# A change to a kernel

A Trainium2 kernel in Tile for eight cores. Each change is traced through the code before it is run; then its result is given, and at the end why.

## The inputs

From the reference program:

~~~python
kernel_name = 'mk_macaron_d1_jaxref_r8_386d3d'
_drawn_inputs = setup_float32
def setup_float32(seed: int=0):
    np.random.seed(seed)
    _w = jnp.asarray
    def _L0_attn_setup():
        import jax, jax.numpy as jnp
        import numpy as np
        HEADS = 16
        DIM_HEADS = 64
        NUM_BUCKETS = 32
        MAX_DISTANCE = 128
        def _relative_position_bucket(rel_pos, num_buckets=NUM_BUCKETS, max_distance=MAX_DISTANCE):
            n = jnp.maximum(-rel_pos, 0)
            max_exact = num_buckets // 2
            is_small = n < max_exact
            nf = jnp.maximum(n, 1).astype(jnp.float32)
            val_if_large = max_exact + (jnp.log(nf / max_exact) / np.log(max_distance / max_exact) * (num_buckets - max_exact)).astype(jnp.int32)
            val_if_large = jnp.minimum(val_if_large, num_buckets - 1)
            return jnp.where(is_small, n, val_if_large)
        key = jax.random.key(0)
        ks = jax.random.split(key, 6)
        B, N, D = (2, 256, 128)
        inner = HEADS * DIM_HEADS
        x = jax.random.normal(ks[0], (B, N, D), dtype=jnp.float32)
        Wq = jax.random.normal(ks[1], (D, inner), dtype=jnp.float32) * 0.02
        Wkv = jax.random.normal(ks[2], (D, 2 * DIM_HEADS), dtype=jnp.float32) * 0.02
        Wout = jax.random.normal(ks[3], (inner, D), dtype=jnp.float32) * 0.02
        bout = jnp.zeros((D,), dtype=jnp.float32)
        rel_emb = jax.random.normal(ks[4], (NUM_BUCKETS, HEADS), dtype=jnp.float32) * 0.02
        return {'x': x, 'Wq': Wq, 'Wkv': Wkv, 'Wout': Wout, 'bout': bout, 'rel_emb': rel_emb}
    _L0_attn_in = _L0_attn_setup()
    def _L0_ffn_setup():
        import jax, jax.numpy as jnp
        import numpy as np
        E = 8
        K = 2
        D = 128
        key = jax.random.key(0)
        k0, k1, k2, k3 = jax.random.split(key, 4)
        x = jax.random.normal(k0, (2, 256, D), dtype=jnp.float32)
        gate_w = jax.random.normal(k1, (D, E), dtype=jnp.float32) * 0.02
        fc_w = jax.random.normal(k2, (E, D, 4 * D), dtype=jnp.float32) * 0.02
        proj_w = jax.random.normal(k3, (E, 4 * D, D), dtype=jnp.float32) * 0.02
        return {'x': x, 'gate_w': gate_w, 'fc_w': fc_w, 'proj_w': proj_w}
    _L0_ffn_in = _L0_ffn_setup()
    _d = {'L0_attn_x': _L0_attn_in['x'], 'L0_attn_Wq': _L0_attn_in['Wq'], 'L0_attn_Wkv': _L0_attn_in['Wkv'], 'L0_attn_Wout': _L0_attn_in['Wout'], 'L0_attn_bout': _L0_attn_in['bout'], 'L0_attn_rel_emb': _L0_attn_in['rel_emb'], 'L0_ffn_gate_w': _L0_ffn_in['gate_w'], 'L0_ffn_fc_w': _L0_ffn_in['fc_w'], 'L0_ffn_proj_w': _L0_ffn_in['proj_w']}
    _x0 = _d['L0_attn_x']
    _d['L0_attn_x'] = jax.random.normal(jax.random.fold_in(jax.random.key(0), 1), (8, 512, 128), dtype=_x0.dtype)
    del _x0
    return _d
def setup_float32(seed=0):
    import zlib
    import numpy as np
    out = dict(_drawn_inputs(seed))
    spreads = {'L0_attn_bout': (0.0, 0.1)}
    factors = {'L0_attn_Wq': 8.0, 'L0_attn_Wkv': 3.43, 'L0_attn_Wout': 3.478, 'L0_attn_rel_emb': 8.0}
    for name, (base, spread) in spreads.items():
        noise = np.random.default_rng([zlib.crc32(name.encode()), seed]).standard_normal(out[name].shape)
        drawn = base * np.exp(spread * noise) if base else spread * noise
        out[name] = jnp.asarray(drawn.astype(out[name].dtype))
    for name, factor in factors.items():
        out[name] = (out[name] * factor).astype(out[name].dtype)
    return out
def setup_inputs():
    return {k: jnp.asarray(v).astype(jnp.bfloat16) for k, v in setup_float32(0).items()}
~~~

## The kernel

This version passes the check below. Parts that the changes do not touch are left out, as marked.

~~~python
import numpy as np
import ml_dtypes
import concourse.bass as bass
import concourse.tile as tile
from concourse import mybir
F32 = mybir.dt.float32
BF = mybir.dt.bfloat16
ACTF = mybir.ActivationFunctionType
ALU = mybir.AluOpType
AX = mybir.AxisListType
P = 128
NH = 16
E = 8
EPS = 1e-5
CAP = 64
# ... lines 16 to 39 left out
class Plan:
# ... lines 41 to 47 left out
    def op(self, eng, fn, reads=(), writes=(), alloc=(), rel=0):
        t = Task()
        t.rel, t.grp = rel, self.grp
        t.eng, t.fn, t.idx = eng, fn, len(self.tasks)
        t.deps = {d for k in reads for d in self.writers[k]}
        t.succ, t.pools, t.keys = [], list(alloc), set(reads) | set(writes)
        for d in t.deps:
            self.tasks[d].succ.append(t.idx)
        for k in writes:
            self.writers.setdefault(k, []).append(t.idx)
        for k in t.keys:
            self.users.setdefault(k, []).append(t.idx)
        self.tasks.append(t)
        return t
    def order(self):
# ... lines 63 to 68 left out
        slots = {p: [0.0] * n for p, n in self.pools.items()}
# ... lines 70 to 72 left out
        while left:
            best = None
            for e in "PAVGS":
# ... lines 76 to 99 left out
                key = (st + (t.eng[e] if len(t.eng) > 1 else 0), -t.prio)
# ... lines 101 to 116 left out
        return sorted(out, key=lambda t: (t.start, t.idx))
def kernel(tc, ins, outs):
# ... lines 119 to 128 left out
    with tc.sbuf_pool(name="const", bufs=1) as cp, tc.psum_pool(name="big", bufs=2) as pbig, \
# ... lines 130 to 134 left out
        ENG = {"V": nc.vector, "G": nc.gpsimd}
        ps = {}
        def sb(name, shape, dt=F32):
            return cp.tile(shape, dt, name=name)
        def psum(key, shape, dt=F32):
            pool, tag = {"big": (pbig, "big"), "y": (py, "y"), "misc": (pm, "misc")}[key[0]]
            ps[key[1]] = pool.tile(shape, dt, name=tag, tag=tag)
            return ps[key[1]]
        def copy(e, dst, src):
            if e == "A":
                nc.scalar.copy(dst, src)
            else:
                ENG[e].tensor_copy(dst, src)
        xs = sb("xs", [P, 4, P], BF)
        gws = sb("gws", [P, E], BF)
# ... lines 150 to 160 left out
        lb = sb("lb", [P, E])
        wg = sb("wg", [P, 9, 2, E])
        l1 = [sb("l1_%d" % i, [P, E]) for i in range(4)]
        bos = sb("bos", [P, P], BF)
        wz = sb("wz", [P, 512], BF)
        ident = sb("ident", [P, P], BF)
        tri = sb("tri", [P, P], BF)
        ioi = sb("ioi", [P, CAP], mybir.dt.int32)
        iota = sb("iota", [P, CAP, E], BF)
# ... lines 170 to 173 left out
        rcs = sb("rcs", [P, 4, NH])
        cnt = sb("cnt", [P, 4])
        ones = sb("ones", [P, 1])
        masks = sb("masks", [P, 4, 2, E], BF)
        slots = sb("slots", [P, 4, 2, E], BF)
# ... lines 179 to 231 left out
        arrive("bos", 15500)
        def warm(nm, n, after=(), cols=256, rel=0):
            for i in range(n):
                def f(e, i=i):
                    if i == 0:
                        psum(("big", nm), [P, 512])
                    nc.tensor.matmul(ps[nm][:, 0:cols], wz[:, 0:P], wz[:, 0:cols], start=True, stop=True)
                op({"P": cols / (1.2 if nm == "warm" else 1.95)}, f, list(after) if i == 0 else [nm], [nm], [("big", nm)] if i == 0 else (), rel=rel)
        PL.grp = -1
        warm("warm", 25, rel=600)
        PL.grp = 7
# ... lines 243 to 254 stand in the diff
            nc.scalar.activation(vts[:, 0:256], ps["vps"][:, 0:256], ACTF.Exp, scale=8.0)
        op({"A": 264}, f, ["vps", "exp0"], ["vts"])
        def f(e):
            nc.scalar.copy(vy[:], ps["vps"][:, 128:256])
        op({"A": 160}, f, ["vps"], ["vy"])
        def f(e):
            nc.sync.dma_start(out=vt_d[:, :], in_=vts[:])
            vta = vt_d[:, :]
            for q4 in range(2):
                for g in range(2):
                    src = bass.AP(vta.tensor, vta.offset + (q4 * 8 + g) * 384, [[1, P], [768, 4], [1, 256]])
                    nc.sync.dma_start(out=ebr[:, q4, g, :, :], in_=src)
        op({"S": 4500}, f, ["vts"], ["ebr"], rel=13500)
        table(ACTF.Gelu, ["vts"], "gl")
        gc, gm = sb("gc", [P, E]), sb("gm", [P, E])
        gcs = sb("gcs", [P, 2, E], BF)
        avg = sb("avg", [P, P], BF)
# ... lines 272 to 278 stand in the diff
        PL.grp = 1
        def f(e):
            nc.vector.scalar_tensor_tensor(gc[:], gm[:], 1.0 / P, gws[:], ALU.mult, ALU.add)
            nc.vector.tensor_copy(gcs[:, 0, :], gc[:])
            nc.vector.tensor_tensor(gcs[:, 1, :], gc[:], gcs[:, 0, :], ALU.subtract)
        op({"V": 480}, f, ["gms"], ["gcs"], rel=8000)
        PL.grp = 10
        def f(e):
            for g in range(2):
                nc.gpsimd.tensor_copy(wkk[:, g, :], wks[:, 0, :])
        op({"G": 400}, f, ["wks"], ["wkk"])
        def f(e):
            nc.gpsimd.tensor_copy(wvg[:, 0:64], wks[:, 1, :])
            nc.gpsimd.tensor_copy(wvg[:, 64:], gws[:])
        op({"G": 400}, f, ["wks", "gws"], ["wvg"])
        PL.grp = 0
        def f(e):
            m = psum(("misc", "woT"), [P, 8, P], BF)
            for c in range(8):
                nc.tensor.transpose(m[:, c, :], wos[:, c, 0:P], ident[:])
        op({"P": 530}, f, ["wos"], ["woT"], [("misc", "woT")])
        def f(e):
            copy(e, woT[:], ps["woT"][:])
        op({"V": 598, "A": 904}, f, ["woT"], ["woTs"])
        def f(e):
            m = psum(("misc", "wog"), [P, 9, 2, E])
# ... lines 305 to 317 stand in the diff
        def layernorm(nm, src, skey, split):
            st, mv, rs = sb(nm + "st", [P, 2, 6]), sb(nm + "mv", [P, 2, 2]), sb(nm + "rs", [P, 2])
            xn = sb(nm + "xn", [P, 2, P], BF)
            for t in range(2):
                def f(e, t=t):
                    nc.vector.bn_stats(st[:, t, :], src[t])
                op({"V": 202}, f, [skey[t]], [nm + "st%d" % t])
                def f(e, t=t):
                    nc.vector.bn_aggr(mv[:, t, :], st[:, t, :])
                op({"V": 75}, f, [nm + "st%d" % t], [nm + "mv%d" % t])
            for ts in ((0,), (1,)) if split else ((0, 1),):
                sl = slice(ts[0], ts[-1] + 1)
# ... lines 330 to 340 stand in the diff
            for t in range(2):
                def f(e, t=t):
                    if t == 0:
                        psum(("misc", nm + "T"), [P, 256], BF)
                    nc.tensor.transpose(ps[nm + "T"][:, t * P:(t + 1) * P], xn[t], ident[:])
                op({"P": 66}, f, [keys[t]] + ([nm + "T"] if t else []), [nm + "T"], [("misc", nm + "T")] if t == 0 else ())
            def f(e):
                copy(e, xnT[:], ps[nm + "T"][:])
            op({"V": 198, "A": 264}, f, [nm + "T"], [nm + "xnT"])
            return xnT
        class FFN:
            def __init__(self, idx, tiles, src, skey, second, last, gate_key):
                self.idx, self.tiles, self.both, self.skey, self.second, self.last = idx, tiles, src, skey, second, last
# ... lines 354 to 357 left out
                self.cw = sb(nm + "cw", [P, 4, 2, P], BF)
# ... lines 359 to 363 left out
                self.z, self.ms, self.w = sb(nm + "z", [P, 2, E]), sb(nm + "ms", [P, 2]), sb(nm + "w", [P, 2, E], BF)
            def route(self, ts, l, lkey, rs, xn):
                nm, idx, n = self.nm, self.idx, len(ts)
                sl = slice(ts[0], ts[-1] + 1)
                sf = "".join(map(str, ts))
                m8, z, ms, w = self.m8, self.z, self.ms, self.w
                mask, slot = masks[:, idx, sl, :], slots[:, idx, sl, :]
                def f(e):
                    for i, t in enumerate(ts):
                        nc.vector.max(m8[:, t, :], l()[:, i, :])
                op({"V": 73 * n}, f, [lkey], [nm + "m8" + sf])
                def f(e):
                    nc.vector.tensor_tensor(mask, l(), m8[:, sl, 1:2].broadcast_to([P, n, E]), ALU.is_ge)
                op({"V": 85}, f, [lkey, nm + "m8" + sf], [nm + "mask" + sf, nm + "masks"])
# ... lines 378 to 402 stand in the diff
                def f(e):
                    nc.vector.scalar_tensor_tensor(z[:, sl, :], self.l[:, sl, :], 2.0, ms[:, sl].unsqueeze(2).broadcast_to([P, n, E]), ALU.mult, ALU.subtract)
                op({"V": 85}, f, [nm + "lc" + sf, nm + "ms" + sf], [nm + "zr" + sf])
                def f(e):
                    ENG[e].tensor_tensor(z[:, sl, :], z[:, sl, :], rs[:, sl].unsqueeze(2).broadcast_to([P, n, E]), ALU.mult)
                op({"V": 85, "G": 180}, f, [nm + "zr" + sf] + [nm + "rs%d" % t for t in ts], [nm + "z" + sf])
                def f(e):
                    nc.scalar.activation(z[:, sl, :], z[:, sl, :], ACTF.Tanh, scale=0.5)
                op({"A": 107}, f, [nm + "z" + sf, self.gate_key], [nm + "th" + sf])
                def f(e):
                    ENG[e].tensor_scalar(w[:, sl, :], z[:, sl, :], 1.0, 0.25, ALU.add, ALU.mult)
                op({"V": 77, "G": 180}, f, [nm + "th" + sf], [nm + "w" + sf])
                for t in ts:
                    def f(e, t=t):
                        dst = (self.gt[t][:] if t == 0 else self.gt[t][:, :, ::-1, :]).rearrange("p k j s -> p s k j")
                        g_ = self.G[t][:].rearrange("p s (k j) -> p s k j", j=2)
                        w_ = w[:, t, :].rearrange("p (k j) -> p k j", j=2).unsqueeze(1).broadcast_to([P, CAP, 4, 2])
                        ENG[e].tensor_tensor(dst, g_, w_, ALU.mult)
                    op({"G": 2261, "V": 600}, f, [nm + "w" + sf, nm + "G%d" % t], [nm + "gw%d" % t])
            def front(self, order=(0, 1)):
                nm = self.nm
                if not self.second:
                    xn, rs, self.mv = layernorm(nm, self.src, self.skey, False)
                    xnT = transposed(nm, self.src, self.skey)
                    def f(e):
                        lg = psum(("misc", nm + "lg"), [P, 2, E])
                        for t in range(2):
                            nc.tensor.matmul(lg[:, t, :], xnT[:, t * P:(t + 1) * P], gws[:], start=True, stop=True)
                    op({"P": 40}, f, [nm + "xnT", "gws"], [nm + "lg"], [("misc", nm + "lg")])
                    for t in range(2):
                        def f(e, t=t):
                            nc.vector.scalar_tensor_tensor(self.l[:, t, :], gm[:], self.mv[:, t, 0:1], ps[nm + "lg"][:, t, :], ALU.mult, ALU.add)
                        op({"V": 138}, f, [nm + "lg", nm + "mv%d" % t, "gms"], [nm + "lc01"])
                    self.route((0, 1), lambda: self.l[:], nm + "lc01", rs, xn)
                else:
                    xn, rs, _ = layernorm(nm, self.src, self.skey, True)
                    for t in order:
                        ib = self.tiles[t]
                        def f(e, t=t, ib=ib):
                            nc.vector.tensor_tensor(self.l[:, t, :], ps["v%dop" % ib][:, P:], l1[ib][:], ALU.add)
                        op({"V": 77}, f, ["v%dop" % ib, "l1_%d" % ib], [nm + "lc%d" % t])
                        self.route((t,), lambda t=t: self.l[:, t:t + 1, :], nm + "lc%d" % t, rs, xn)
                        if self.last:
                            def f(e, t=t):
                                for u in range(2):
                                    nc.sync.dma_start(out=resb[t * 64:(t + 1) * 64, u, :], in_=self.src[t][u::2, :])
                            op({"S": 1400}, f, [self.skey[t]], [nm + "res"])
                def f(e):
                    ct = psum(("misc", nm + "ct"), [P, 4, 2, P], BF)
                    for k in range(4):
                        for t in range(2):
                            nc.tensor.transpose(ct[:, k, t, :], self.gt[t][:, k, :, :].rearrange("p j s -> p (j s)"), ident[:])
                op({"P": 530}, f, [nm + "gw0", nm + "gw1"], [nm + "ct"], [("misc", nm + "ct")])
                def f(e):
                    copy(e, self.cw[:], ps[nm + "ct"][:])
                op({"V": 598, "A": 904}, f, [nm + "ct"], [nm + "cw"])
            def combine(self, o, ks):
                if self.last:
                    for k in ks:
                        for t in range(2):
                            for u in range(2):
# ... lines 464 to 473 stand in the diff
                for k in range(4):
                    def f(e, k=k):
                        hps = psum(("big", nm + "h%d" % k), [P, 2, 4, P])
                        for j in range(2):
                            for c in range(4):
                                nc.tensor.matmul(hps[:, j, c, :], fcs[:, 2 * k + j, c::4],
                                                 xg[k // 2][:, k % 2, 2 * j:2 * j + 2, :], start=True, stop=True)
                    op({"P": 530}, f, [nm + "xg%d" % (k // 2), "fc%d" % k], [nm + "h%d" % k], [("big", nm + "h%d" % k)])
                    def f(e, k=k):
                        nc.scalar.activation(self.hT[k][:], ps[nm + "h%d" % k][:], ACTF.Gelu)
                    op({"A": 904}, f, [nm + "h%d" % k, table], [nm + "hT%d" % k, nm + "gelus"])
                    def f(e, k=k):
                        y = psum(("y", nm + "y%d" % k), [P, 2, P])
                        for j in range(2):
                            for c in range(4):
                                nc.tensor.matmul(y[:, j, :], self.hT[k][:, j, c, :], pjs[:, 2 * k + j, c, :], start=(c == 0), stop=(c == 3))
                    op({"P": 530}, f, [nm + "hT%d" % k, "pj%d" % k], [nm + "y%d" % k], [("y", nm + "y%d" % k)])
                    for h in range(2 if self.last else 1):
                        def f(e, k=k, h=h):
                            if not self.last:
                                copy(e, self.ys[k][:], ps[nm + "y%d" % k][:])
                                return
                            y = ps[nm + "y%d" % k][h * 64:(h + 1) * 64, :, :]
                            copy(e, self.ys[k][h * 64:(h + 1) * 64, :, :], y if h == 0 else y[:, ::-1, :])
                        op({"V": 331, "A": 264}, f, [nm + "y%d" % k], [nm + "ys%d" % k])
                pool = "misc" if split else "y"
                for ks in [(0, 1, 2, 3)] if not split else [(0, 1), (2,), (3,)]:
                    def f(e, ks=ks):
                        if ks[0] == 0:
# ... lines 503 to 515 stand in the diff
                        nc.vector.tensor_tensor(half[:], ps[nm + "o0"][:], self.both, ALU.add)
                    op({"V": 331}, f, [nm + "o0"], [nm + "half"])
                    def f(e):
                        nc.vector.tensor_tensor(dst, ps[nm + "o1"][:], half[:], ALU.add)
                    op({"V": 331}, f, [nm + "o1", nm + "half"], dkey)
        qT = [sb("qT%d" % i, [P, 8, 256], BF) for i in range(2)]
        kT = [sb("kT%d" % i, [P, 256], BF) for i in range(2)]
        def qkv(hf):
            nm = "a%d" % hf
            src, skey = x1[2 * hf:2 * hf + 2], ["x1_%d" % (2 * hf + t) for t in range(2)]
            xn, rs, _ = layernorm(nm, src, skey, False)
            xnT = transposed(nm, xn, [nm + "xn0", nm + "xn1"])
            def f(e):
                kp = psum(("misc", nm + "kp"), [P, 256])
                nc.tensor.matmul(kp[:], wkk[:].rearrange("p a b -> p (a b)"), xnT[:], start=True, stop=True)
            op({"P": 131}, f, [nm + "xnT", "wkk"], [nm + "kp"], [("misc", nm + "kp")])
            def f(e):
                copy(e, kT[hf][:], ps[nm + "kp"][:])
            op({"V": 331, "A": 264}, f, [nm + "kp"], [nm + "k"])
            for h4 in range(4):
                def f(e, h4=h4):
                    qp = psum(("misc", nm + "qp%d" % h4), [P, 2, 256])
                    for k in range(2):
                        hp = h4 * 2 + k
                        nc.tensor.matmul(qp[:, k, :], wqs[:, hp * P:(hp + 1) * P], xnT[:], start=True, stop=True)
                op({"P": 263}, f, [nm + "xnT", "wqs"], [nm + "qp%d" % h4], [("misc", nm + "qp%d" % h4)])
                def f(e, h4=h4):
                    copy(e, qT[hf][:, h4 * 2:h4 * 2 + 2, :], ps[nm + "qp%d" % h4][:])
                op({"V": 598, "A": 478}, f, [nm + "qp%d" % h4], [nm + "q%d" % (h4 // 2)])
            def f(e):
                vp = psum(("misc", nm + "vp"), [P, 2, 64 + E])
                for t in range(2):
                    nc.tensor.matmul(vp[:, t, :], xnT[:, t * P:(t + 1) * P], wvg[:], start=True, stop=True)
            op({"P": 70}, f, [nm + "xnT", "wvg"], [nm + "vp"], [("misc", nm + "vp")])
# ... lines 550 to 560 stand in the diff
            for t in range(2):
                def f(e, t=t):
                    nc.gpsimd.tensor_tensor(xb[2 * hf + t][:], src[t], bos[:], ALU.add)
                op({"G": 381}, f, [skey[t], "bos"], ["xb%d" % (2 * hf + t)])
        pts = {}
        def scores(ib):
            hf, isl = ib // 2, slice((ib % 2) * P, (ib % 2 + 1) * P)
            for q4 in range(2):
                for jb in range(ib + 1):
                    nm = "s%d%d%d" % (ib, jb, q4)
                    pt = pts[ib, jb, q4] = ptp.tile([P, 2, 4, P], BF, name=nm + "p")
                    delta = ib - jb
                    def f(e, jb=jb, q4=q4, nm=nm):
                        sp = psum(("big", nm), [P, 2, 4, P])
# ... lines 575 to 581 stand in the diff
                    if delta <= 1:
                        for g in range(2):
                            def f(e, pt=pt, q4=q4, delta=delta, g=g):
                                fac = ebr[:, q4, g, :, ((1 - delta) * P):((2 - delta) * P)][:, :, ::-1]
                                ENG[e].tensor_tensor(pt[:, g, :, :], pt[:, g, :, :], fac, ALU.mult)
                            op({"V": 335, "G": 1130} if ib == 0 or g == 0 else {"G": 1130}, f, [nm + "e", "ebr"], ["p%d%d%d" % (ib, q4, g)])
                    else:
                        op({"A": 0}, lambda e: None, [nm + "e"], ["p%d%d%d" % (ib, q4, g) for g in range(2)])
        def av(ib):
            at = sb("at%d" % ib, [P, NH, 64], BF)
            aT = sb("aT%d" % ib, [P, 8, P], BF)
            nm = "v%d" % ib
            for q4 in range(2):
                for g in range(2):
                    def f(e, q4=q4, g=g):
                        ov = psum(("y", nm + "o%d%d" % (q4, g)), [P, 4, 65])
# ... lines 598 to 604 stand in the diff
                        h0 = 8 * q4 + g
                        nc.vector.reciprocal(rcs[:, ib, h0:h0 + 7:2].unsqueeze(2), ov[:, :, 64:65])
                    op({"V": 90}, f, [nm + "o%d%d" % (q4, g)], [nm + "rc%d%d" % (q4, g), "sums"])
                    def f(e, q4=q4, g=g):
                        ov = ps[nm + "o%d%d" % (q4, g)]
                        h0 = 8 * q4 + g
                        rc = rcs[:, ib, h0:h0 + 7:2].unsqueeze(2)
                        nc.vector.tensor_tensor(at[:, h0:h0 + 7:2, :], ov[:, :, 0:64], rc.broadcast_to([P, 4, 64]), ALU.mult)
                    op({"V": 335}, f, [nm + "o%d%d" % (q4, g), nm + "rc%d%d" % (q4, g)], [nm + "at%d" % q4])
                def f(e, q4=q4):
                    tp = psum(("misc", nm + "t%d" % q4), [P, 4, P], BF)
                    atf = at[:].rearrange("p h d -> p (h d)")
# ... lines 617 to 623 stand in the diff
            def f(e):
                o = psum(("misc", nm + "op"), [P, P + E])
                for c in range(8):
                    nc.tensor.matmul(o[:], aT[:, c, :], wos[:, c, :], start=(c == 0), stop=(c == 7))
            op({"P": 560}, f, [nm + "aT", "wogs"], [nm + "op"], [("misc", nm + "op")])
            def f(e):
                nc.vector.tensor_tensor(x2[ib], ps[nm + "op"][:, 0:P], xb[ib][:], ALU.add)
            op({"V": 202}, f, [nm + "op", "xb%d" % ib], ["x2_%d" % ib])
# ... lines 632 to 649 left out
        for i, ib in enumerate((1, 3, 2, 0)):
# ... lines 651 to 665 left out
        PL.grp = 9
        bad = sb("bad", [1, 1], mybir.dt.int32)
        tots = sb("tots", [1, 1])
        def count(dst, src, lo, hi, nm, shape):
            ok = sb(nm, shape)
            nc.vector.tensor_scalar(ok[:], src, lo, None, ALU.is_ge)
            nc.vector.scalar_tensor_tensor(ok[:], src, hi, ok[:], ALU.is_le, ALU.mult, accum_out=dst)
        tops = sb("tops", [P, 2])
# ... lines 674 to 686 stand in the diff
        op({"V": 320}, f, ["f%dslots" % i for i in range(4)], ["cnt"])
# ... lines 688 to 698 stand in the diff
            def tp(pool, shape, dt=F32, nm="sf"):
                cnt_[0] += 1
                return pool.tile(shape, dt, name="%s%d" % (nm, cnt_[0]), tag=nm)
            def misc(shape, dt=F32):
                return pm.tile(shape, dt, name="misc", tag="misc")
            with tc.sbuf_pool(name="safe", bufs=1) as q1, tc.sbuf_pool(name="safe2", bufs=2) as q2:
                e8 = tp(q1, [P, E], nm="e8")
                e8i = tp(q1, [P, E], mybir.dt.int32, nm="e8i")
                nc.gpsimd.iota(e8i[:], pattern=[[-1, E]], base=E, channel_multiplier=0)
                V.tensor_copy(e8[:], e8i[:])
                def norm(src):
                    st, mv, rs = tp(q2, [P, 6], nm="st"), tp(q2, [P, 2], nm="mv"), tp(q2, [P, 1], nm="rs")
# ... lines 711 to 714 left out
                    xn = tp(q2, [P, P], BF, nm="xn")
                    V.tensor_scalar(xn[:], src, mv[:, 0:1], rs[:], ALU.subtract, ALU.mult)
                    return xn
                def transpose(dst, src, dt=BF):
                    m = misc([P, P], dt)
                    T.transpose(m[:], src, ident[:])
                    V.tensor_copy(dst, m[:])
# ... lines 722 to 728 left out
                def ffn(src, dst):
                    xn = norm(src)
# ... lines 731 to 748 left out
                        hp = pbig.tile([P, 4, P], F32, name="big", tag="big")
# ... lines 750 to 757 left out
                dist, lb = tp(q1, [32, 640], BF, nm="dist"), tp(q1, [16, 640], nm="lb")
# ... lines 759 to 770 left out
                for t in range(4):
                    sl = slice((t % 2) * P, (t % 2 + 1) * P)
                    xn = norm(res[t][:])
# ... lines 774 to 785 left out
                for t in range(4):
                    n = P * (t + 1)
                    sl = slice((t % 2) * P, (t % 2 + 1) * P)
                    at = tp(q2, [P, NH, 64], BF, nm="at")
                    for h in range(NH):
# ... lines 791 to 793 left out
                        sp = pbig.tile([P, 512], F32, name="big", tag="big")
                        rows = slice((h % 2) * 64, (h % 2 + 1) * 64)
# ... lines 796 to 831 left out
        one = PL.order()
# ... lines 833 to 845 left out
        with tc.collective(replica_groups=[list(range(8))], shared_outs=[every[0][:], every[1][:]], sems=2) as cc:
            for hf in range(2):
                cc.remote_dma_broadcast_einops(every[hf][:], x3[hf][:].rearrange("p t d -> p (t d)"), remote_sem=cc.sems[hf], repeat="R p f -> S p R f")
            for hf in range(2):
                cc.wait_inc(cc.sems[hf], 16, acquire=[every[hf][:]])
                for t, ib in enumerate(pairs[hf]):
                    dst = out[:, ib * P:(ib + 1) * P, :]
# ... lines 853 to 856 left out
~~~

## The check

Each version is built for the chip and then run in the instruction-level simulator with its race detector on. The run must end, and the outputs must be finite and agree with the reference within bounds. A version can fail by a data race, a semaphore race, a deadlock, NaN or inf, wrong values, a read of memory that it has not written, or a refusal by the build. The simulator fills memory that was never written with NaN and refuses most reads of bytes that still belong to an earlier tile. Tile gives a tile its slot at its first write; tiles of one tag take their slots in the order in which the code first writes them, while other ready work may be reordered; a deadlock over slots is found when the kernel is built.

## Change 1, to the kernel above

~~~diff
--- before.py
+++ after.py
@@ -243,12 +243,12 @@
         def f(e):
             vps = psum(("misc", "vps"), [16, 384])
             nc.tensor.matmul(vps[:], embs[:], ohs[:], start=True, stop=True)
-        op({"P": 200}, f, ["const"], ["vps"], [("misc", "vps")])
+        op({"P": 390}, f, ["const"], ["vps"], [("misc", "vps")])
         vy = sb("vy", [16, 128])
         def table(func, after, key):
             def f(e):
                 nc.scalar.activation(gl[:], cmh[0:16, 0:1], func)
-            op({"A": 1400}, f, after, [key], rel=900)
+            op({"A": 1380}, f, after, [key], rel=900)
         PL.grp = 10
         table(ACTF.Exp, [], "exp0")
         def f(e):
@@ -272,7 +272,7 @@
         def f(e):
             m = psum(("misc", "gm"), [P, E])
             nc.tensor.matmul(m[:], avg[:], gws[:], start=True, stop=True)
-        op({"P": 60}, f, ["gws"], ["gm"], [("misc", "gm")])
+        op({"P": 10}, f, ["gws"], ["gm"], [("misc", "gm")])
         def f(e):
             nc.vector.tensor_copy(gm[:], ps["gm"][:])
         op({"V": 73}, f, ["gm"], ["gms"])
@@ -305,13 +305,13 @@
             for c in range(9):
                 lhsT = woT[:, c, :] if c < 8 else boc[:].broadcast_to([P, P])
                 nc.tensor.matmul(m[:, c, :, :].rearrange("p i e -> p (i e)"), lhsT, gcs[:].rearrange("p i e -> p (i e)"), start=True, stop=True)
-        op({"P": 350}, f, ["woTs", "gcs", "bos"], ["wog"], [("misc", "wog")])
+        op({"P": 317}, f, ["woTs", "gcs", "bos"], ["wog"], [("misc", "wog")])
         def f(e):
             nc.vector.tensor_copy(wg[:], ps["wog"][:])
-        op({"V": 210}, f, ["wog"], ["wgs"])
+        op({"V": 215}, f, ["wog"], ["wgs"])
         def f(e):
             ENG[e].tensor_tensor(wos[:, :, P:], wg[:, 0:8, 0, :], wg[:, 0:8, 1, :], ALU.add)
-        op({"V": 130, "G": 300}, f, ["wgs"], ["wogs"])
+        op({"V": 135, "G": 300}, f, ["wgs"], ["wogs"])
         def f(e):
             ENG[e].tensor_tensor(lb[:], wg[:, 8, 0, :], wg[:, 8, 1, :], ALU.add)
         op({"V": 77, "G": 180}, f, ["wgs"], ["lb"])
@@ -330,11 +330,11 @@
                 def f(e, sl=sl, n=len(ts)):
                     nc.gpsimd.tensor_scalar(rs[:, sl], mv[:, sl, 1], EPS, None, ALU.add)
                     nc.gpsimd.tensor_tensor(rs[:, sl], rs[:, sl], cmh[:, 0:n], ALU.pow)
-                op({"G": 930}, f, [nm + "mv%d" % t for t in ts], [nm + "rs%d" % t for t in ts])
+                op({"G": 942 if len(ts) == 2 else 781}, f, [nm + "mv%d" % t for t in ts], [nm + "rs%d" % t for t in ts])
             for t in range(2):
                 def f(e, t=t):
                     ENG[e].tensor_scalar(xn[:, t, :], src[t], mv[:, t, 0:1], rs[:, t:t + 1], ALU.subtract, ALU.mult)
-                op({"V": 250, "G": 400}, f, [nm + "rs%d" % t], [nm + "xn%d" % t])
+                op({"V": 250, "G": 763}, f, [nm + "rs%d" % t], [nm + "xn%d" % t])
             return [xn[:, t, :] for t in range(2)], rs, mv
         def transposed(nm, xn, keys):
             xnT = sb(nm + "xnT", [P, 256], BF)
@@ -378,25 +378,27 @@
                 def f(e):
                     cu = psum(("misc", nm + "cu" + sf), [P, n, E])
                     nc.tensor.matmul(cu[:].rearrange("p t e -> p (t e)"), tri[:], mask.rearrange("p t e -> p (t e)"), start=True, stop=True)
-                op({"P": 60}, f, [nm + "mask" + sf], [nm + "cu" + sf], [("misc", nm + "cu" + sf)])
+                op({"P": 10}, f, [nm + "mask" + sf], [nm + "cu" + sf], [("misc", nm + "cu" + sf)])
                 def f(e):
                     nc.vector.tensor_tensor(slot, ps[nm + "cu" + sf][:], mask, ALU.mult)
                 op({"V": 85}, f, [nm + "cu" + sf], [nm + "slot" + sf, nm + "slots"])
                 for t in ts:
                     def f(e, t=t):
-                        ENG[e].tensor_tensor(self.G[t][:], iota[:], slots[:, idx, t, :].unsqueeze(1).broadcast_to([P, CAP, E]), ALU.is_equal)
-                    op({"V": 335, "G": 1107}, f, [nm + "slot" + sf], [nm + "G%d" % t])
-                def f(e):
-                    gp = psum(("big" if n == 2 else "misc", nm + "gp" + sf), [P, n, CAP, E])
-                    for i, t in enumerate(ts):
-                        nc.tensor.matmul(gp[:, i, :, :], xn[t], self.G[t][:], start=True, stop=True)
-                op({"P": 270 * n}, f, [nm + k + "%d" % t for k in ("G", "xn") for t in ts], [nm + "gp" + sf], [("big" if n == 2 else "misc", nm + "gp" + sf)])
+                        nc.vector.tensor_tensor(self.G[t][:], iota[:], slots[:, idx, t, :].unsqueeze(1).broadcast_to([P, CAP, E]), ALU.is_equal)
+                    op({"V": 335}, f, [nm + "slot" + sf], [nm + "G%d" % t])
+                for i, t in enumerate(ts):
+                    gk = nm + "gp%d" % t
+                    pool = "misc" if n == 1 else ('y', 'y')[idx]
+                    def f(e, t=t, gk=gk, pool=pool):
+                        gp = psum((pool, gk), [P, CAP, E])
+                        nc.tensor.matmul(gp[:], xn[t], self.G[t][:], start=True, stop=True)
+                    op({"P": 270}, f, [nm + "G%d" % t, nm + "xn%d" % t], [gk], [(pool, gk)])
                 for kh in range(2):
                     for i, t in enumerate(ts):
-                        def f(e, t=t, i=i, kh=kh):
+                        def f(e, t=t, kh=kh):
                             dst = self.xg[kh][:, :, 0::3, :] if t == 0 else self.xg[kh][:, :, 1:3, :]
-                            copy(e, dst, ps[nm + "gp" + sf][:, i, :, 4 * kh:4 * kh + 4].rearrange("p s (k j) -> p k j s", j=2))
-                        op({"V": 331, "A": 264}, f, [nm + "gp" + sf], [nm + "xg%d" % kh])
+                            copy(e, dst, ps[nm + "gp%d" % t][:, :, 4 * kh:4 * kh + 4].rearrange("p s (k j) -> p k j s", j=2))
+                        op({"V": 331, "A": 264}, f, [nm + "gp%d" % t], [nm + "xg%d" % kh])
                 def f(e):
                     nc.vector.tensor_reduce(ms[:, sl], m8[:, sl, 0:2], AX.X, ALU.add)
                 op({"V": 73}, f, [nm + "m8" + sf], [nm + "ms" + sf])
@@ -464,10 +466,13 @@
                                 nc.tensor.matmul(o[u][t * 64:(t + 1) * 64, :], self.cw[:, k, t, u::2], self.ys[k][:, t, :], start=(k == 0), stop=(k == 3))
                 else:
                     for t in range(2):
+                        for u in range(2 if not self.second else 0):
+                            rows = slice(u * 64, (u + 1) * 64)
+                            nc.tensor.matmul(o[u][:, t, :], ident[rows, :], self.both[rows, t, :], start=True, stop=False)
                         for k in ks:
                             for u in range(2):
                                 rows = slice(u * 64, (u + 1) * 64)
-                                nc.tensor.matmul(o[u][:, t, :], self.cw[rows, k, t, :], self.ys[k][rows, t ^ u, :], start=(k == 0), stop=(k == 3))
+                                nc.tensor.matmul(o[u][:, t, :], self.cw[rows, k, t, :], self.ys[k][rows, t ^ u, :], start=(k == 0 and self.second), stop=(k == 3))
             def back(self, table, dst, dkey, split=False):
                 nm, xg = self.nm, self.xg
                 o = []
@@ -503,13 +508,18 @@
                             for t in range(2):
                                 o.append(psum((pool, nm + "o%d" % t), [P, P] if self.last else [P, 2, P]))
                         self.combine(o, ks)
-                    op({"P": len(ks) * (270 if self.last else 140)}, f, [nm + "ys%d" % k for k in ks] + [nm + "cw"] + ([nm + "o0", nm + "o1"] if ks[0] else []),
+                    op({"P": len(ks) * 132 + (0 if self.second else 132)}, f, [nm + "ys%d" % k for k in ks] + [nm + "cw"] + ([nm + "o0", nm + "o1"] if ks[0] else []),
                        [nm + "o0", nm + "o1"], [(pool, nm + "o0"), (pool, nm + "o1")] if ks[0] == 0 else ())
                 if self.last:
                     for t in range(2):
                         def f(e, t=t):
                             nc.vector.tensor_tensor(dst[:, t, :], ps[nm + "o%d" % t][:], resb[:, t, :], ALU.add)
                         op({"V": 202}, f, [nm + "o%d" % t, nm + "res"], dkey)
+                elif not self.second:
+                    for t in range(2):
+                        def f(e, t=t):
+                            nc.vector.tensor_tensor(dst[:, t, :], ps[nm + "o0"][:, t, :], ps[nm + "o1"][:, t, :], ALU.add)
+                        op({"V": 202}, f, [nm + "o0", nm + "o1"], [dkey[t]])
                 else:
                     half = sb(nm + "half", [P, 2, P])
                     def f(e):
@@ -550,11 +560,11 @@
             sd = sb(nm + "sd", [P, 2])
             def f(e):
                 nc.vector.reciprocal(sd[:], rs[:])
-            op({"V": 65}, f, [nm + "rs0", nm + "rs1"], [nm + "sd"])
+            op({"V": 81}, f, [nm + "rs0", nm + "rs1"], [nm + "sd"])
             for t in range(2):
                 def f(e, t=t):
                     nc.vector.scalar_tensor_tensor(l1[2 * hf + t][:], ps[nm + "vp"][:, t, 64:], sd[:, t:t + 1], lb[:], ALU.mult, ALU.add)
-                op({"V": 77}, f, [nm + "vp", nm + "sd", "lb"], ["l1_%d" % (2 * hf + t)])
+                op({"V": 138}, f, [nm + "vp", nm + "sd", "lb"], ["l1_%d" % (2 * hf + t)])
             def f(e):
                 copy(e, va[hf][:, :, 0:64], ps[nm + "vp"][:, :, 0:64])
             op({"V": 198, "A": 180}, f, [nm + "vp"], [nm + "v"])
@@ -575,7 +585,7 @@
                         for g in range(2):
                             nc.tensor.matmul(sp[:, g, :, :], kT[jb // 2][g * 64:(g + 1) * 64, (jb % 2) * P:(jb % 2 + 1) * P],
                                              qT[hf][g * 64:(g + 1) * 64, q4 * 4:(q4 + 1) * 4, isl], start=True, stop=True)
-                    op({"P": 285}, f, ["a%dk" % (jb // 2), "a%dq%d" % (hf, q4)], [nm], [("big", nm)])
+                    op({"P": 264}, f, ["a%dk" % (jb // 2), "a%dq%d" % (hf, q4)], [nm], [("big", nm)])
                     def f(e, pt=pt, nm=nm):
                         nc.scalar.activation(pt[:], ps[nm][:], ACTF.Exp, scale=0.125)
                     op({"A": 904}, f, [nm, "exptab"], [nm + "e", "exps"])
@@ -598,7 +608,7 @@
                         for k in range(4):
                             for jb in range(ib + 1):
                                 nc.tensor.matmul(ov[:, k, :], pts[ib, jb, q4][:, g, k, :], va[jb // 2][:, jb % 2, :], start=(jb == 0), stop=(jb == ib))
-                    op({"P": 15 + 133 * (ib + 1)}, f, ["p%d%d%d" % (ib, q4, g)] + ["a%dv" % h for h in range(ib // 2 + 1)], [nm + "o%d%d" % (q4, g)],
+                    op({"P": 132 * (ib + 1)}, f, ["p%d%d%d" % (ib, q4, g)] + ["a%dv" % h for h in range(ib // 2 + 1)], [nm + "o%d%d" % (q4, g)],
                        [("y", nm + "o%d%d" % (q4, g))])
                     def f(e, q4=q4, g=g):
                         ov = ps[nm + "o%d%d" % (q4, g)]
@@ -617,7 +627,7 @@
                     for c in range(4):
                         cc = q4 * 4 + c
                         nc.tensor.transpose(tp[:, c, :], atf[:, cc * P:(cc + 1) * P], ident[:])
-                op({"P": 270}, f, [nm + "at%d" % q4], [nm + "t%d" % q4], [("misc", nm + "t%d" % q4)])
+                op({"P": 264}, f, [nm + "at%d" % q4], [nm + "t%d" % q4], [("misc", nm + "t%d" % q4)])
                 def f(e, q4=q4):
                     copy(e, aT[:, q4 * 4:q4 * 4 + 4, :], ps[nm + "t%d" % q4][:])
                 op({"V": 335, "A": 478}, f, [nm + "t%d" % q4], [nm + "aT"])
@@ -674,13 +684,13 @@
         def f(e):
             nc.vector.tensor_reduce(tops[0:16, 0:1], vy[:], AX.X, ALU.max, apply_absolute_value=True)
             nc.vector.tensor_scalar(cnt[0:16, 1:2], tops[0:16, 0:1], 20.0 / 8, None, ALU.is_le)
-        op({"V": 320}, f, ["vy", "f0gelus"], ["cnt"])
-        op({"V": 300}, lambda e: count(cnt[:, 0:1], rcs[:].rearrange("p a b -> p (a b)"), 1e-30, 1e18, "oks", [P, 64]), ["sums"], ["cnt"])
+        op({"V": 398}, f, ["vy", "f0gelus"], ["cnt"])
+        op({"V": 364}, lambda e: count(cnt[:, 0:1], rcs[:].rearrange("p a b -> p (a b)"), 1e-30, 1e18, "oks", [P, 64]), ["sums"], ["cnt"])
         nch = sb("nch", [P, 8])
         def f(e):
             nc.vector.tensor_reduce(nch[:], masks[:].rearrange("p a t e -> p (a t) e"), AX.X, ALU.add)
         op({"V": 130}, f, ["f%dmasks" % i for i in range(4)], ["nch"])
-        op({"V": 200}, lambda e: count(cnt[:, 3:4], nch[:], 1.5, 2.5, "okn", [P, 8]), ["nch"], ["cnt"])
+        op({"V": 277}, lambda e: count(cnt[:, 3:4], nch[:], 1.5, 2.5, "okn", [P, 8]), ["nch"], ["cnt"])
         def f(e):
             nc.vector.tensor_reduce(tops[:, 1:2], slots[:].rearrange("p a t e -> p (a t e)"), AX.X, ALU.max)
             nc.vector.tensor_scalar(cnt[:, 2:3], tops[:, 1:2], CAP + 0.5, None, ALU.is_le)
@@ -688,11 +698,11 @@
         def f(e):
             tot = psum(("misc", "tot"), [1, 4])
             nc.tensor.matmul(tot[:], ones[:], cnt[:], start=True, stop=True)
-        op({"P": 60}, f, ["cnt"], ["tot"], [("misc", "tot")])
+        op({"P": 138}, f, ["cnt"], ["tot"], [("misc", "tot")])
         def f(e):
             nc.vector.tensor_reduce(tots[:], ps["tot"][:], AX.X, ALU.add)
-            nc.vector.tensor_scalar(bad[:], tots[:], 0.0, None, ALU.is_ge)
-        op({"V": 140}, f, ["tot"], ["bad"])
+            nc.vector.tensor_scalar(bad[:], tots[:], float(P * (64 + 1 + 8) + 16) - 0.5, None, ALU.is_lt)
+        op({"V": 265}, f, ["tot"], ["bad"])
         def safe():
             V, A, T = nc.vector, nc.scalar, nc.tensor
             cnt_ = [0]
~~~

### Trace

1. The diff in its order.
 - Costs only: `vps`, `table`, `gm`, `wog`, `wgs`, `wogs`, the layernorm `rs` and `xn`, `cu`, `sd`, `l1`, scores, `av` and the counters. These alter the order that `PL.order()` picks, not the operands.
 - `route`: one `gp` tile of two batches becomes `gp0` and `gp1`, each `[P, CAP, E]`. They go to tag "y" when n is 2 and to "misc" when n is 1. `G` is now built on the Vector engine only.
 - `combine`: for a first FFN, an identity matmul adds `self.both` into `o[u]`, and the k=0 matmul then has `start=False`.
 - `back`: a first FFN now writes `dst` in one add per t, from `o0` and `o1`. The `half` tile stays for the remaining branch.
 - `bad`: the test `is_ge 0.0` becomes `is_lt 9359.5`.

2. Do the cost edits change any dependency? The `reads`, `writes` and `alloc` lists of those ops stay as they were, for example `["const"], ["vps"], [("misc", "vps")]`. The planned start times move, and with them perhaps the engine of an op that lists two. The body of `order` is mostly left out, but `slots = {p: [0.0] * n for p, n in self.pools.items()}` shows that it plans slots per pool. Tile then orders the real accesses itself. No new cycle appears in the printed lines.

3. Does the new `gp` fit its slot? `[P, 64, 8]` in F32 is 512 × 4 = 2048 bytes, exactly one PSUM bank. Other "y" tiles are `[P, 2, P]` (1024 bytes) and `[P, 4, 65]` (1040 bytes), and each is padded to one bank. The matmul has N = 512, which is the limit. The former tile took 4096 bytes of "big", so nothing grows past a bank.

4. Does the pool index go out of range? `pool = "misc" if n == 1 else ('y', 'y')[idx]`: a second FFN calls `route((t,), ...)`, so n is 1 and the tuple is not indexed. A first FFN calls `route((0, 1), ...)`. That its `idx` is 0 or 1 is set in constructor calls left out. With four FFNs, two of them second, the range fits.

5. Are the `gp` names and closures right?
 - For t=0, `gk` is `nm+"gp0"` and the closure binds it by `gk=gk`. For t=1 it is `gp1`.
 - The readers use `ps[nm + "gp%d" % t]` with dependency `nm+"gp%d"`. Each t has two readers (kh = 0 and 1), after which the slot frees.
 - The view `[:, :, 4*kh:4*kh+4]` gives `p s (k j)` to `p k j s`, that is [P, 2, 2, 64].
 - `dst` is `0::3` (j 0 and 3) for t=0 and `1:3` (j 1 and 2) for t=1. Shapes match.

 If "y" has two slots, `gp0` and `gp1` fill them until the four copies. Those copies need only `xg` and no further "y" slot, so no wait returns to them.

6. Is `G` on the Vector engine legal? `iota`, `slots` and `G` are SBUF operands, as before; only the GpSimd choice is removed.

7. Is the identity matmul legal and correct?
 - `lhsT` is `ident[rows, :]`, [64, 128] in BF. `rhs` is `self.both[rows, t, :]`.
 - `transposed(nm, self.src, self.skey)` sends the same source through `nc.tensor.transpose` into a BF PSUM tile, which fits BF source data such as `xs`. The binding of `self.src` is left out.
 - For u=0 the result is source rows 0–63 on output partitions 0–63 and 0.0 elsewhere. For u=1 it is rows 64–127. The sum over u is the residual, once.

8. Do the accumulation flags hold? `o[u]` is [P, 2, P] in F32, 1 KiB in one bank.
 - t=0: identity u=0 and u=1 with `start=True`, then k=0..3 with `start=(k == 0 and self.second)`, which is False, and stop at k=3.
 - t=1: a new `start=True` clears the whole bank's bits, by the Trainium skill's PSUM page. The t=0 columns are complete by then, and the data stays.

 With `split`, the loop would run per `ks` and restart. The former kernel would have broken there as well on a [P, 2, P] tile, since the t=1 start clears t=0's bits before k=2. The call lines are left out. Within one call over (0, 1, 2, 3) the sums are right.

9. Do row tiles meet in one bank? u=0 uses rows 0–63 into `o[0]`, and u=1 uses rows 64–127 into `o[1]`. Two live tiles are separate slots, hence separate banks. Each bank sees one row tile only.

10. Is the new add legal? The line is `nc.vector.tensor_tensor(dst[:, t, :], ps[nm + "o0"][:, t, :], ps[nm + "o1"][:, t, :], ALU.add)`. Both inputs come from `o.append(psum((pool, nm + "o%d" % t), ...))`, and `psum` allocates from `pbig`, `py` or `pm`, all `tc.psum_pool`. So one VectorE instruction takes two tensor inputs from PSUM. The Trainium skill's PSUM page allows at most one: given two, trn2 reads the second as zeros and reports no error. Neither input is a pointer scalar, so no exception applies.

11. What did the removed lines do? `half = o0 + self.both`, then `dst = o1 + half`: one PSUM input each. The kernel treats `wog` alike, since `nc.vector.tensor_copy(wg[:], ps["wog"][:])` brings it to SBUF before the two halves of `wg` are added. The new line is the only printed instruction with two PSUM tensor inputs.

12. What follows from it? If the build checks the operand rule, it refuses. If it lets the instruction through and the chip's rule is modelled, `dst` becomes `o0` alone: rows 64–127 lose the residual and every row loses half of the expert sum, so values go wrong. If neither applies, the sum is right.

13. Does the new `bad` hide or add anything? The total when all is well is 128 × 64 (`rcs`) + 16 (`vy`) + 128 (slots) + 128 × 8 (`nch`) = 9360. The test `9360 < 9359.5` is false, so `bad` is 0. Before, a sum of non-negative counts was always ≥ 0.0, so `bad` was 1. The lines that act on `bad` are left out; the name suggests that `safe()` now runs only on a failed count. A wrong `x1` would not trip these counts, so nothing would repair step 10.

14. Are the `dkey` pieces right? `[dkey[t]]` gives each x1 key one writer. `qkv` reads `x1_%d`, and both keys are covered.

15. Weighing: the slots, accumulation order, shapes and counter threshold close. One fault stands, on every schedule: two PSUM tensor inputs to a VectorE add. It is met first at the build if the operand rule is checked there; wrong values are the second reading. The forecast is a refusal by the build.

Verdict before the run: the build refuses it (chance of passing: 31 in 100).

### Result

The version was refused by the build.

~~~text
AssertionError: tensor_tensor: in0 and in1 cannot both be in PSUM; an instruction reads at most one non-scalar input from PSUM (copy one to SBUF first)
~~~

## Trying a fix

Step 10 found this fault: the message's tensor_tensor is the new `dst[:, t, :]` add, with in0 `ps[nm + "o0"]` and in1 `ps[nm + "o1"]`. A repair must stage one in SBUF; merging both would put two row tiles in one bank. No other printed line has the slip.

~~~diff
--- before.py
+++ after.py
@@ -517,8 +517,12 @@
                         op({"V": 202}, f, [nm + "o%d" % t, nm + "res"], dkey)
                 elif not self.second:
+                    half = sb(nm + "half", [P, 2, P])
+                    def f(e):
+                        copy(e, half[:], ps[nm + "o0"][:])
+                    op({"V": 331, "A": 264}, f, [nm + "o0"], [nm + "half"])
                     for t in range(2):
                         def f(e, t=t):
-                            nc.vector.tensor_tensor(dst[:, t, :], ps[nm + "o0"][:, t, :], ps[nm + "o1"][:, t, :], ALU.add)
-                        op({"V": 202}, f, [nm + "o0", nm + "o1"], [dkey[t]])
+                            nc.vector.tensor_tensor(dst[:, t, :], ps[nm + "o1"][:, t, :], half[:, t, :], ALU.add)
+                        op({"V": 202}, f, [nm + "o1", nm + "half"], [dkey[t]])
                 else:
                     half = sb(nm + "half", [P, 2, P])
~~~

The copy moves `o0` to an F32 SBUF tile, so each add has one PSUM input, and the residual still comes from the identity matmuls. `half` takes the 1 KiB per partition that the kernel before the change also gave it. The remaining risks were hidden by the refusal: the dtype of `self.both`, the slots of tag "y", and the reversed `bad` test, whose arms are left out. They weigh less than the closed fault, so a pass is likely. Chance of passing: 80 in 100.

The patched version passed the check.

The run confirms the forecast of a pass; the patched version was not run on a chip. The patch cures the fault for the check and keeps the identity matmuls. It gives up the direct add from both tiles: one more copy and the tile `half`, with both adds after that copy. "A repair must stage one in SBUF" is too strong: one bank could take both row tiles with a wait between them. No single hunk is proven.

## Why change 1 failed

The Trainium skill's PSUM page gives the rule: a VectorE instruction may take at most one tensor input from PSUM. The build checks it when the instruction is made, so no schedule avoids it. Before the change, `self.both` was added to `o0` into the SBUF tile `half`, and `o1` was added to that. Each instruction then had one PSUM input.

On a chip. The build refuses this version, so no program exists and nothing reaches a chip.

The trace in hindsight. The forecast was right. Step 10 decided it, and step 11 correctly shows how `half` kept one PSUM input per add. Step 11 calls those lines removed, but they stay under the last `else`; first FFNs only bypass them.

Step 12 is false in "every row loses half of the expert sum": for each t, `o0` holds one `j` half, so a row's two chosen experts can lie both in it, one in it or none.

Step 10's "all `tc.psum_pool`" rests partly on left-out pool lines; the message settles it for the two inputs. Steps 4, 7 and 14 rest on left-out constructor and call lines, and step 5's two slots are a guess. Step 13's 9360 recounts correctly, though `cnt`'s initial values are left out. Its claim that a wrong `x1` would not trip the counts is unsupported: `x1` feeds the attention and through it the second FFNs' routing, so it can change `rcs` and `slots`, which are counted.

The refusal settles step 12's first branch. The patched version keeps the identity matmuls, the order of accumulation, the "y" slots and the new `bad` test, and it passes as a whole. That agrees with steps 3 to 9. It does not show which arm `bad` selected, since the lines that act on it are left out.

To carry over. When a residual is folded into a matmul accumulation and an SBUF staging tile is dropped, check each VectorE add that remains for two tensor inputs from PSUM.
